# A change to a kernel

A Trainium2 kernel in Tile for eight cores. Each change is traced through the code before it is run; then its result is given, and at the end why.

## The inputs

From the reference program:

~~~python
kernel_name = 'mk_adaln_d1_jaxref_r8_9622e4'
~~~

The reference program's inputs, by name, type and shape, before any split over the cores:

~~~text
L0_attn_input: bfloat16 [8, 512, 128]
L0_attn_qkv: bfloat16 [128, 3, 16, 64]
L0_attn_q_bias: bfloat16 [16, 64]
L0_attn_positional: bfloat16 [32, 16, 64]
L0_attn_out_kernel: bfloat16 [1024, 128]
L0_attn_out_bias: bfloat16 [128]
L0_ffn_Wg: bfloat16 [128, 16]
L0_ffn_bg: bfloat16 [16]
L0_ffn_W1: bfloat16 [16, 128, 512]
L0_ffn_b1: bfloat16 [16, 512]
L0_ffn_W2: bfloat16 [16, 512, 128]
L0_ffn_b2: bfloat16 [16, 128]
L0_c: bfloat16 [8, 128]
L0_wmod: bfloat16 [128, 768]
~~~

## The kernel

This version passes the check below.

~~~python
import contextlib
import numpy as np
import ml_dtypes
import concourse.bass as bass
import concourse.tile as tile
from concourse import mybir
from concourse.kernels.custom_comms.operand import DstId, remote_transfer
from concourse.libnrt import PhysicalAddress, get_dma_mask_from_physical, logical_to_physical_core_id
BF = mybir.dt.bfloat16
F16 = mybir.dt.float16
F32 = mybir.dt.float32
I32 = mybir.dt.int32
ALU = mybir.AluOpType
AF = mybir.ActivationFunctionType
AX = mybir.AxisListType
S, D, NH, HS, NF = 512, 128, 16, 64, 32
NE, HID, CAP = 16, 512, 256
NT = 4
SLOT = 32
NOV = 15
NSLOT = 1024
QS = float((3.0 * D * HS * NH) ** -0.25)
OS = float((NH * HS * D) ** -0.25)
KAPPA = float(np.sqrt(2.0) * NF ** -0.5 * HS ** -0.5)
MAGIC = 12582912.0
OFF = [0, 512, 896, 1152]
UNITS = [[0], [1], [2, 3]]
def input_shard_spec():
    b = ("core_a", "core_b", "hbm")
    return {"L0_attn_input": (b, None, None), "L0_c": (b, None)}
def _tables():
    pos = np.arange(S, dtype=np.float64)[:, None]
    idx = np.arange(NF)[None, :]
    ang = pos * 1250 ** (-(idx // 2 * 2) / NF)
    sn, cs = np.sin(ang).T, np.cos(ang).T
    even = (np.arange(NF) % 2 == 0)[:, None]
    key = np.where(even, sn, cs)
    t1 = np.where(even, -cs, cs) * (KAPPA * QS)
    t2 = sn * (KAPPA * QS)
    one = np.ones((64, S))
    ta = np.concatenate([one, t1, t2])
    tb = np.concatenate([t1, t2, one])
    swap = np.zeros((128, 32))
    swap[np.arange(32), np.arange(32) ^ 1] = 1
    small = np.concatenate([np.eye(128), swap, np.triu(np.ones((128, 128)), 1)], axis=1)
    bf = ml_dtypes.bfloat16
    return small.astype(bf), np.concatenate([ta, tb], axis=1).astype(bf), np.concatenate([key, key]).astype(bf)
def kernel(tc, ins, outs):
    nc = tc.nc
    V, A, G, T, SY = nc.vector, nc.scalar, nc.gpsimd, nc.tensor, nc.sync
    out = outs[0]
    pid = G.partition_id()
    tabs = _tables()
    smalld = nc.inline_tensor(tabs[0], name="tsmall")
    rotd = nc.inline_tensor(tabs[1], name="trot")
    keyd = nc.inline_tensor(tabs[2], name="tkey")
    with (
        tc.tile_pool(name="sb", bufs=1) as sb,
        tc.tile_pool(name="wk", bufs=2) as wk,
        contextlib.ExitStack() as stack,
    ):
        ps = stack.enter_context(tc.tile_pool(name="ps", bufs=1, space=bass.MemoryType.PSUM))
        def pS():
            return ps.tile([128, 2, 512], F32, name="pS", tag="S", bufs=2)
        def pSb():
            return ps.tile([128, 512], BF, name="pSb", tag="S", bufs=2)
        def pO(shape=(128, 512), dt=F32):
            return ps.tile(list(shape), dt, name="pO", tag="O", bufs=1)
        def pT(dt=F32, n=512):
            return ps.tile([128, n], dt, name="pT", tag="T", bufs=3)
        def tl(shape, dt, name):
            return sb.tile(shape, dt, name=name)
        warm = tl([128, 512], BF, "warm")
        V.memset(warm[:], 1.0)
        ones = warm[:, 0:128]
        scr = tl([128, 1], F32, "scr")
        A.activation(scr[:], warm[:, 0:1], AF.Exp)
        x = tl([128, NT, D], BF, "x")
        SY.dma_start(out=x[:], in_=ins["L0_attn_input"][0].rearrange("(t p) d -> p t d", p=128))
        cT = tl([128, 1], BF, "cT")
        A.dma_start(out=cT[:], in_=ins["L0_c"][:, :].rearrange("o d -> d o"))
        tab = tl([128, 288], BF, "tab")
        SY.dma_start(out=tab[:], in_=smalld[:, :])
        wmod = tl([128, 768], BF, "wmod")
        A.dma_start(out=wmod[:], in_=ins["L0_wmod"][:, :])
        qkv = tl([128, 3, 1024], BF, "qkv")
        def ldqkv(i):
            SY.dma_start(out=qkv[:, i, :], in_=ins["L0_attn_qkv"][:, i].rearrange("d n h -> d (n h)"))
        ldqkv(0)
        posn = tl([32, 1024], BF, "posn")
        A.dma_start(out=posn[:], in_=ins["L0_attn_positional"][:, :, :].rearrange("f n h -> f (n h)"))
        qbr = tl([8, 128], BF, "qbr")
        A.dma_start(out=qbr[:], in_=ins["L0_attn_q_bias"][:, :].rearrange("(g a) h -> g (a h)", a=2))
        ldqkv(1)
        rot = tl([128, 2, 512], BF, "rot")
        SY.dma_start(out=rot[:].rearrange("p a b -> p (a b)"), in_=rotd[:, :])
        NK = 3
        KA = [tl([128, 512], BF, f"KA{s}") for s in range(NK)]
        KB = [tl([128, 512], BF, f"KB{s}") for s in range(NK)]
        for s in range(NK):
            SY.dma_start(out=KA[s][64:128, :], in_=keyd[:, :])
            SY.dma_start(out=KB[s][0:64, :], in_=keyd[:, :])
            if s == 0:
                ldqkv(2)
        xr = tl([128, NT, D], BF, "xr")
        ob = tl([128, D], BF, "ob")
        wo = tl([128, 8, D], BF, "wo")
        wg = tl([128, NE], BF, "wg")
        bg = tl([1, NE], BF, "bg")
        b1 = tl([128, HID], BF, "b1")
        G.memset(b1[:], 0.0)
        b2 = tl([NE, D], BF, "b2")
        w1 = tl([128, NE, 512], BF, "w1")
        w2 = tl([128, NE, 4, D], BF, "w2")
        def ldlate(g):
            if g == 0:
                SY.dma_start(out=ob[:], in_=ins["L0_attn_out_bias"][:].unsqueeze(0).to_broadcast([128, D]))
                SY.dma_start(out=wo[:], in_=ins["L0_attn_out_kernel"][:, :].rearrange("(g p) d -> p g d", p=128))
            elif g == 1:
                SY.dma_start(out=xr[:], in_=ins["L0_attn_input"][0].rearrange("(p t) d -> p t d", t=NT))
                SY.dma_start(out=wg[:], in_=ins["L0_ffn_Wg"][:, :])
                SY.dma_start(out=bg[:], in_=ins["L0_ffn_bg"][:].unsqueeze(0))
            elif g == 2:
                for k in range(4):
                    SY.dma_start(out=b1[32 * k:32 * k + NE, :], in_=ins["L0_ffn_b1"][:, :])
                SY.dma_start(out=b2[:], in_=ins["L0_ffn_b2"][:, :])
        def ldw(i):
            e0 = (i % 4) * 4
            if i < 4:
                SY.dma_start(out=w1[:, e0:e0 + 4, :], in_=ins["L0_ffn_W1"][e0:e0 + 4].rearrange("e d h -> d e h"))
            else:
                SY.dma_start(out=w2[:, e0:e0 + 4].rearrange("p e a b -> p e (a b)"), in_=ins["L0_ffn_W2"][e0:e0 + 4].rearrange("e (p c) d -> p e (c d)", c=4))
        ident = tab[:, 0:128]
        swap = tab[:, 128:160]
        triS = tab[:, 160:288]
        V1 = tl([128, NT, NH, 65], BF, "V1")
        G.memset(V1[:, :, :, 64:65], 1.0)
        onesf = tl([128, 16], F32, "onesf")
        G.memset(onesf[:], 1.0)
        half = tl([128, NT], F32, "half")
        G.memset(half[:], -0.5)
        fb = tl([1, 1], F32, "fb")
        G.memset(fb[:], 255.5)
        ioi = tl([128, NSLOT], I32, "ioi")
        G.iota(ioi[:], pattern=[[1, NSLOT]], base=0, channel_multiplier=0)
        pidi = tl([128, 8], I32, "pidi")
        G.iota(pidi[:], pattern=[[128, 8]], base=0, channel_multiplier=1)
        def moments(src, nm, mid=None, rs=None, fill=None):
            st = wk.tile([128, NT, 6], F32, name="st" + nm, tag="lnst")
            mv = wk.tile([128, NT, 2], F32, name="mv" + nm, tag="lnmv")
            if rs is None:
                rs = tl([128, NT], F32, "rs" + nm)
            ve = wk.tile([128, NT], F32, name="ve" + nm, tag="lnve")
            def stat(t):
                V.bn_stats(st[:, t, :], src(t))
            def aggr(t):
                V.bn_aggr(mv[:, t, :], st[:, t, :])
            def power(h):
                c = slice(2 * h, 2 * h + 2)
                V.tensor_scalar(ve[:, c], mv[:, c, 1], 1e-5, None, op0=ALU.add)
                G.tensor_tensor(rs[:, c], ve[:, c], half[:, c], op=ALU.pow)
            stat(0)
            stat(1)
            if mid is not None:
                mid()
            stat(2)
            aggr(0)
            aggr(1)
            stat(3)
            power(0)
            if fill is not None:
                fill()
            aggr(2)
            aggr(3)
            power(1)
            return mv, rs
        ET = mybir.EngineType
        man = tc.manual_schedule(engines={ET.PE, ET.Activation, ET.DVE, ET.Pool, ET.SP})
        man.__enter__()
        pw0 = pS()
        for _ in range(7):
            T.matmul(pw0[:, 0, :], lhsT=ones, rhs=warm[:], start=True, stop=True)
        th = tl([128, 1], F32, "th")
        A.activation(th[:], cT[:], AF.Tanh, scale=0.5)
        xh = tl([128, NT, D], BF, "xh")
        pidmi = tl([128, 1], I32, "pidmi")
        sl = tl([128, 1], F32, "sl")
        sil = tl([128, 1], BF, "sil")
        def silu():
            V.tensor_scalar(sl[:], th[:], 1.0, 0.5, op0=ALU.add, op1=ALU.mult)
            V.tensor_tensor(sil[:], sl[:], cT[:], op=ALU.mult)
        mva, rsa = moments(lambda t: x[:, t, :], "a", fill=silu)
        pm = pT()
        for k in range(6):
            T.matmul(pm[:, k:k + 1], lhsT=wmod[:, k * 128:(k + 1) * 128], rhs=sil[:], start=True, stop=True)
        modc = tl([128, 6], F32, "modc")
        ca1 = tl([128, 2], F32, "ca1")
        def xhat(t):
            V.tensor_scalar(xh[:, t, :], x[:, t, :], mva[:, t, 0:1], rsa[:, t:t + 1], op0=ALU.subtract, op1=ALU.mult)
        V.tensor_scalar(pidmi[:], pidi[:, 0:1], 31, None, op0=ALU.bitwise_and)
        xhat(0)
        xhat(1)
        V.tensor_copy(modc[:], pm[:, 0:6])
        xhat(2)
        xhat(3)
        V.tensor_scalar(ca1[:, 0:1], modc[:, 1:2], 1.0, None, op0=ALU.add)
        V.tensor_scalar(ca1[:, 1:2], modc[:, 4:5], 1.0, None, op0=ALU.add)
        WQ = [tl([128, 8, 128], BF, f"WQ{ab}") for ab in range(2)]
        wqv = qkv[:, 0, :].rearrange("p (g a c) -> p g a c", a=2, c=64)
        G.tensor_copy(WQ[0][:, :, 0:64], wqv[:, :, 0, :])
        G.tensor_copy(WQ[1][:, :, 64:128], wqv[:, :, 1, :])
        iof = tl([128, NSLOT], F16, "iof")
        io16 = tl([128, 16], F32, "io16")
        rev16 = tl([128, 16], F32, "rev16")
        e32 = tl([128, 16], F32, "e32")
        e32m = tl([128, 16], F32, "e32m")
        pidf = tl([128, 8], F32, "pidf")
        E = tl([128, NSLOT], BF, "E")
        lmask = tl([128, 16], F32, "lmask")
        identh = tl([128, 128], F16, "identh")
        ctx = tl([128, 16], F32, "ctx")
        sbc = tl([128, 1], BF, "sbc")
        cvec = tl([128, 16], F32, "cvec")
        pidm = tl([128, 1], F32, "pidm")
        rmask = tl([128, 8], F32, "rmask")
        G.tensor_copy(iof[:, 0:512], ioi[:, 0:512])
        G.tensor_copy(iof[:, 512:1024], ioi[:, 512:1024])
        G.tensor_copy(io16[:], ioi[:, 0:16])
        G.tensor_scalar(rev16[:], io16[:], -1.0, 16.0, op0=ALU.mult, op1=ALU.add)
        G.tensor_scalar(e32[:], io16[:], 32.0, -1.0, op0=ALU.mult, op1=ALU.add)
        G.tensor_scalar(e32m[:], io16[:], 32.0, -480.0, op0=ALU.mult, op1=ALU.add)
        G.tensor_copy(pidf[:], pidi[:])
        G.tensor_copy(pidm[:], pidmi[:])
        G.tensor_scalar(E[:, 0:512].rearrange("p (a b) -> p a b", b=SLOT), io16[:].unsqueeze(2).to_broadcast([128, 16, SLOT]), pidm[:, 0:1], None, op0=ALU.is_equal)
        G.memset(lmask[:, 0:8], 1.0)
        G.memset(lmask[:, 8:16], 0.0)
        G.tensor_copy(rmask[:], lmask[:, bass.ds(8 - pid, 8)])
        G.memset(ctx[:, 0:1], 0.0)
        ptq = pO((128, 1024), BF)
        wqT = tl([128, 8, 128], BF, "wqT")
        for g in range(8):
            T.transpose(ptq[:, g * 128:(g + 1) * 128], qkv[:, 0, g * 128:(g + 1) * 128], ident)
        A.copy(wqT[:, 0:4, :].rearrange("p a b -> p (a b)"), ptq[:, 0:512])
        ptp = pT(BF, 512)
        for g in range(8):
            T.transpose(ptp[:, g * 64:g * 64 + 32], posn[:, g * 128:(g + 1) * 128], ident[0:32, 0:32])
            T.transpose(ptp[:, g * 64 + 32:g * 64 + 64], posn[:, g * 128:(g + 1) * 128], swap[0:32, :])
        posT = tl([128, 8, 64], BF, "posT")
        A.copy(posT[:].rearrange("p a b -> p (a b)"), ptp[:])
        ptr = pT(BF, 512)
        for t in range(NT):
            T.transpose(ptr[:, t * 128:(t + 1) * 128], xh[:, t, :], ident)
        V.tensor_copy(wqT[:, 4:8, :].rearrange("p a b -> p (a b)"), ptq[:, 512:1024])
        hT = tl([128, S], BF, "hT")
        V.tensor_scalar(hT[:], ptr[:], ca1[:, 0:1], modc[:, 0:1], op0=ALU.mult, op1=ALU.add)
        pw = [pS(), pS()]
        for ab in range(2):
            r = slice(ab * 64, ab * 64 + 64)
            for g in range(8):
                T.matmul(pw[ab][:, 0, g * 64:(g + 1) * 64], lhsT=wqT[r, g, :], rhs=posT[r, g, :], start=True, stop=True)
        pqb = pT(BF, 512)
        T.transpose(pqb[:, 0:8], qbr[:], ident[0:8, 0:8])
        qbc = tl([128, 8], BF, "qbc")
        V.tensor_copy(qbc[:], pqb[:, 0:8])
        A.copy(WQ[0][:, :, 64:128], pw[0][:, 0, :].rearrange("p (g c) -> p g c", g=8))
        V.tensor_copy(WQ[1][:, :, 0:64], pw[1][:, 0, :].rearrange("p (g c) -> p g c", g=8))
        bc = tl([128, 2, 8], F32, "bc")
        def qbias():
            V.tensor_scalar(bc[0:64, 0, :], qbc[0:64, :], 1.0 / QS, None, op0=ALU.mult)
            V.tensor_scalar(bc[64:128, 1, :], qbc[64:128, :], 1.0 / QS, None, op0=ALU.mult)
            pcb = pO()
            for g in range(8):
                T.matmul(pcb[64:128, g:g + 1], lhsT=posT[0:64, g, :], rhs=qbc[0:64, g:g + 1], start=True, stop=True)
                T.matmul(pcb[0:64, 8 + g:9 + g], lhsT=posT[64:128, g, :], rhs=qbc[64:128, g:g + 1], start=True, stop=True)
            V.tensor_scalar(bc[64:128, 0, :], pcb[64:128, 0:8], 1.0 / QS, None, op0=ALU.mult)
            V.tensor_scalar(bc[0:64, 1, :], pcb[0:64, 8:16], 1.0 / QS, None, op0=ALU.mult)
        KSC = QS * QS / 8.0
        def proj_v(t, hf, eng):
            pv_ = pT()
            T.matmul(pv_[:], lhsT=hT[:, t * 128:(t + 1) * 128], rhs=qkv[:, 2, hf * 512:(hf + 1) * 512], start=True, stop=True)
            eng(V1[:, t, hf * 8:(hf + 1) * 8, 0:64], pv_[:].rearrange("p (n h) -> p n h", h=64))
        def proj_q1(g, ab):
            pq = pT()
            T.matmul(pq[:], lhsT=WQ[ab][:, g, :], rhs=hT[:], start=True, stop=True)
            q = wk.tile([128, S], BF, name=f"Q{ab}", tag=f"Q{ab}", bufs=2)
            V.scalar_tensor_tensor(q[:], pq[:], bc[:, ab, g:g + 1], rot[:, ab, :], op0=ALU.add, op1=ALU.mult)
            return q
        def proj_k(g, direct):
            s = g % NK
            pk = pT()
            T.matmul(pk[:], lhsT=qkv[:, 1, g * 128:(g + 1) * 128], rhs=hT[:], start=True, stop=True)
            if direct:
                A.mul(KA[s][0:64, :], pk[0:64, :], KSC)
                A.mul(KB[s][64:128, :], pk[64:128, :], KSC)
            else:
                k2 = wk.tile([128, S], BF, name="k2", tag="k2", bufs=2)
                A.mul(k2[:], pk[:], KSC)
                SY.dma_start(out=KA[s][0:64, :], in_=k2[0:64, :])
                SY.dma_start(out=KB[s][64:128, :], in_=k2[64:128, :])
        oT = tl([128, 8, S], BF, "oT")
        rinv = tl([128, 8, NT, 2], F32, "rinv")
        def newPT():
            return wk.tile([128, 2, 1280], BF, name="PT", tag="PT", bufs=2)
        def score_unit(g, Q, PT, u, negm=None):
            K = (KA[g % NK], KB[g % NK])
            sp = pS()
            n = 0
            for j in u:
                w = S - 128 * j
                for ab in range(2):
                    T.matmul(sp[:, ab, n:n + w], lhsT=K[ab][:, j * 128:(j + 1) * 128], rhs=Q[ab][:, j * 128:S], start=True, stop=negm is None)
                    if negm is not None:
                        T.matmul(sp[:, ab, n:n + w], lhsT=ident[0:2, ab:ab + 1].to_broadcast([2, 128]), rhs=negm[:, j * 128:S], start=False, stop=True)
                n += w
            o0 = OFF[u[0]]
            A.activation(PT[:, :, o0:o0 + n], sp[:, :, 0:n], AF.Exp)
            for j in u:
                blk = PT[:, :, OFF[j]:OFF[j] + 128]
                G.affine_select(blk, blk, pattern=[[0, 2], [1, 128]], compare_op=ALU.is_ge, fill=0.0, base=0, channel_multiplier=-1)
        def newON():
            return wk.tile([128, NT, 128], BF, name="oN", tag="oN", bufs=2)
        def pv_half(g, PT, oN, b, tag="O"):
            o = ps.tile([128, 2, 2, 65], F32, name="pv", tag=tag, bufs=2 if tag == "S" else 1)
            for ii in range(2):
                i = 2 * b + ii
                for ab in range(2):
                    for j in range(i + 1):
                        c0 = OFF[j] + (i - j) * 128
                        T.matmul(o[:, ii, ab, :], lhsT=PT[:, ab, c0:c0 + 128], rhs=V1[:, j, 2 * g + ab, :], start=(j == 0), stop=(j == i))
            norm_half(rinv[:, g, 2 * b:2 * b + 2, :], o, oN, b)
        def norm_half(ri, o, oN, b):
            V.reciprocal(ri, o[:, :, :, 64])
            dst = oN[:, 2 * b:2 * b + 2, :].rearrange("p i (a h) -> p i a h", a=2)
            V.tensor_tensor(dst, o[:, :, :, 0:64], ri.unsqueeze(3).to_broadcast([128, 2, 2, 64]), op=ALU.mult)
        def transp(g, oN, engs):
            pt = pT(BF, 512)
            n = len(engs)
            for h in range(n):
                i0, i1 = h * NT // n, (h + 1) * NT // n
                for i in range(i0, i1):
                    T.transpose(pt[:, i * 128:(i + 1) * 128], oN[:, i, :], ident)
                dst = oT[:, g, i0 * 128:i1 * 128]
                engs[h](dst, pt[:, i0 * 128:i1 * 128])
        def gates_a():
            pg = pT()
            for i, k in enumerate((2, 5)):
                T.matmul(pg[:, i * 128:(i + 1) * 128], lhsT=sil[:].to_broadcast([128, 128]), rhs=wmod[:, k * 128:(k + 1) * 128], start=True, stop=True)
            A.copy(graw[:], pg[:, 0:256])
        graw = tl([128, 256], F32, "graw")
        gsg = tl([128, 256], F32, "gsg")
        gmag = tl([128, 256], F32, "gmag")
        gab = tl([128, 2, 128], F32, "gab")
        wos = tl([128, 8, D], BF, "wos")
        gas = tl([128, D], F32, "gas")
        gob = tl([128, D], F32, "gob")
        gobh = tl([128, D], BF, "gobh")
        gb2 = tl([33, D], BF, "gb2")
        G.memset(gb2[:], 0.0)
        gsteps = [
            lambda: G.tensor_scalar(gsg[:], graw[:], 0.0, 2.0, op0=ALU.is_ge, op1=ALU.mult),
            lambda: G.tensor_scalar(gsg[:], gsg[:], -1.0, None, op0=ALU.add),
            lambda: G.tensor_tensor(gmag[:], graw[:], gsg[:], op=ALU.mult),
            lambda: G.tensor_scalar(gmag[:], gmag[:], 0.25, None, op0=ALU.max),
            lambda: G.tensor_tensor(gab[:].rearrange("p a b -> p (a b)"), gmag[:], gsg[:], op=ALU.mult),
            lambda: G.tensor_scalar(gas[:], gab[:, 0, :], QS * OS, None, op0=ALU.mult),
            lambda: G.tensor_tensor(wos[:, 0:4], wo[:, 0:4], gas[:].unsqueeze(1).to_broadcast([128, 4, D]), op=ALU.mult),
            lambda: G.tensor_tensor(wos[:, 4:8], wo[:, 4:8], gas[:].unsqueeze(1).to_broadcast([128, 4, D]), op=ALU.mult),
            lambda: G.tensor_tensor(gob[:], gab[:, 0, :], ob[:], op=ALU.mult),
            lambda: G.tensor_copy(gobh[:], gob[:]),
            lambda: (G.tensor_copy(gb2[0:1, :], gob[0:1, :]), G.tensor_tensor(gb2[32:33, :], gob[32:33, :], gobh[32:33, :], op=ALU.subtract)),
            lambda: G.tensor_copy(sbc[:], modc[:, 3:4]),
            lambda: G.tensor_copy(identh[:], ident),
            lambda: G.tensor_scalar(wgs[:], wg[:], ca1[:, 1:2], None, op0=ALU.mult),
            lambda: G.tensor_copy(wgsb[:], wgs[:]),
        ]
        wgs = tl([128, NE], F32, "wgs")
        wgsb = tl([128, NE], BF, "wgsb")
        wgc = tl([128, NE], BF, "wgc")
        def router_consts():
            pcv = pT()
            T.matmul(pcv[:, 0:16], lhsT=sbc[:].to_broadcast([128, 128]), rhs=wg[:], start=True, stop=False, skip_group_check=True)
            T.matmul(pcv[:, 0:16], lhsT=ones[0:1, :], rhs=bg[:], start=False, stop=True, skip_group_check=True)
            T.matmul(pcv[:, 16:32], lhsT=ones, rhs=wgsb[:], start=False, stop=True, skip_group_check=True)
            V.tensor_copy(cvec[:], pcv[:, 0:16])
            V.scalar_tensor_tensor(wgc[:], pcv[:, 16:32], -1.0 / D, wgs[:], op0=ALU.mult, op1=ALU.add)
        def gstep(n):
            for _ in range(n):
                if gsteps:
                    gsteps.pop(0)()
        proj_k(0, True)
        qbias()
        Qn = [proj_q1(0, 0), proj_q1(0, 1)]
        proj_k(1, False)
        PTs, oNs = {}, {}
        for g in range(7):
            Q = Qn
            Qn = [None, None]
            PTs[g] = newPT()
            score_unit(g, Q, PTs[g], UNITS[0])
            gstep(g > 1)
            if g >= 1:
                oNs[g - 1] = newON()
                pv_half(g - 1, PTs[g - 1], oNs[g - 1], 0)
            if g < 7:
                Qn[0] = proj_q1(g + 1, 0)
            if g >= 2:
                transp(g - 2, oNs[g - 2], [V.tensor_copy])
            elif g == 0:
                proj_v(0, 0, V.tensor_copy)
            score_unit(g, Q, PTs[g], UNITS[1])
            gstep(g > 1)
            if g < 7:
                Qn[1] = proj_q1(g + 1, 1)
            score_unit(g, Q, PTs[g], UNITS[2])
            if g >= 1:
                pv_half(g - 1, PTs[g - 1], oNs[g - 1], 1)
            if g == 0:
                proj_v(1, 0, A.copy)
            if g < 6:
                proj_k(g + 2, False)
            if g == 0:
                proj_v(2, 0, V.tensor_copy)
                proj_v(3, 0, A.copy)
            if 1 <= g < 5:
                proj_v(g - 1, 1, A.copy if g % 2 == 0 else V.tensor_copy)
            if g == 1:
                gates_a()
            if g == 6:
                router_consts()
            gstep(g > 0)
            if g:
                ldw(g - 1)
            ldlate(g)
        def residual(hs=(0, 1)):
            for h in hs:
                T.matmul(py[h][:, 0:256], lhsT=ident, rhs=xr[:, 2 * h:2 * h + 2, :].rearrange("p a b -> p (a b)"), start=True, stop=False, skip_group_check=True)
                T.matmul(py[h][:, 0:256].rearrange("p (a b) -> p a b", b=D), lhsT=ones[0:33, :], rhs=gb2[:].unsqueeze(1).to_broadcast([33, 2, D]), start=False, stop=False, skip_group_check=True)
        def pyt(t):
            return py[t // 2][:, (t % 2) * 128:(t % 2 + 1) * 128]
        def outproj(lhs, w, last=False):
            for t in range(NT):
                T.matmul(pyt(t), lhsT=lhs.rearrange("p (q t) -> p t q", t=NT)[:, t, :], rhs=w, start=False, stop=last, skip_group_check=True)
        def oproj(g):
            outproj(oT[:, g, :], wos[:, g, :], g == 7)
        x1 = tl([128, NT, D], F32, "x1")
        xh2 = tl([128, NT, D], BF, "xh2")
        PTs[7] = newPT()
        score_unit(7, Qn, PTs[7], UNITS[0])
        gstep(30)
        oNs[6] = newON()
        pv_half(6, PTs[6], oNs[6], 0)
        score_unit(7, Qn, PTs[7], UNITS[1])
        transp(5, oNs[5], [V.tensor_copy])
        py = [pT(), pT()]
        residual((0,))
        score_unit(7, Qn, PTs[7], UNITS[2])
        residual((1,))
        allx = [tl([128, 8, 2, D], BF, f"allx{k}") for k in range(2)]
        for k in range(2):
            A.mul(allx[k][:].rearrange("p (a r) t d -> p a (r t d)", a=4), warm[:].unsqueeze(1).to_broadcast([128, 4, 512]), 0.0)
        pv_half(6, PTs[6], oNs[6], 1)
        ldw(6)
        ldw(7)
        oNs[7] = newON()
        pv_half(7, PTs[7], oNs[7], 0, "S")
        oproj(0)
        transp(6, oNs[6], [V.tensor_copy])
        oproj(1)
        pv_half(7, PTs[7], oNs[7], 1, "S")
        def transp7(h):
            pt = pSb()
            for i in range(2 * h, 2 * h + 2):
                T.transpose(pt[:, i * 128:(i + 1) * 128], oNs[7][:, i, :], ident)
            V.tensor_copy(oT[:, 7, h * 256:(h + 1) * 256], pt[:, h * 256:(h + 1) * 256])
        for g in range(2, 6):
            oproj(g)
        transp7(0)
        transp7(1)
        oproj(6)
        rv = rinv[:].rearrange("p a b c -> p (a b c)")
        ok1 = tl([128, 64], F32, "ok1")
        G.tensor_scalar(ok1[:], rv, 1e-30, None, op0=ALU.is_ge)
        ok2 = tl([128, 64], F32, "ok2")
        G.tensor_scalar(ok2[:], rv, 1e25, None, op0=ALU.is_le)
        ok = tl([128, 64], BF, "ok")
        G.tensor_tensor(ok[:], ok1[:], ok2[:], op=ALU.mult)
        pf = pO()
        T.matmul(pf[0:1, 0:64], lhsT=ones[:, 0:1], rhs=ok[:], start=True, stop=True)
        bad64 = tl([1, 64], F32, "bad64")
        bad = tl([1, 1], I32, "bad")
        badf = tl([1, 1], F32, "badf")
        A.activation(bad64[:], pf[0:1, 0:64], AF.Relu, scale=-2.0, bias=fb[:], accum_out=badf[:])
        A.copy(bad[:], badf[:])
        oproj(7)
        xb = tl([128, NT, D], BF, "xb")
        nmr = tl([128, NT], F32, "nmr")
        ngm = tl([128, NT], F32, "ngm")
        rs2 = tl([128, NT], F32, "rs2")
        h2T = tl([128, S], BF, "h2T")
        lgs = tl([128, NT * 16], F32, "lgs")
        def ln2():
            def cpx(h):
                A.copy(xb[:, 2 * h:2 * h + 2, :].rearrange("p a b -> p (a b)"), py[h][:, 0:256])
            cpx(1)
            mv, rs = moments(pyt, "b", lambda: cpx(0), rs2)
            ptr2 = pSb()
            for t in (2, 3, 0, 1):
                T.transpose(ptr2[:, t * 128:(t + 1) * 128], xb[:, t, :], ident)
            A.copy(h2T[:], ptr2[:])
            pl = pO()
            for t in range(NT):
                T.matmul(pl[:, t * 16:(t + 1) * 16], lhsT=h2T[:, t * 128:(t + 1) * 128], rhs=wgc[:], start=True, stop=True)
            A.copy(lgs[:], pl[:, 0:64])
            V.tensor_scalar(ngm[:], mv[:, :, 0], -1.0, None, op0=ALU.mult)
        ln2()
        man.__exit__(None, None, None)
        flag = nc.values_load(bad[0:1, 0:1], min_val=0, max_val=20000)
        with tc.If(flag > 0):
            negmask = tl([128, 128], BF, "negmask")
            G.memset(negmask[:], 0.0)
            G.affine_select(negmask[:], negmask[:], pattern=[[-1, 128]], compare_op=ALU.is_ge, fill=-1e30, base=0, channel_multiplier=1)
            residual()
            bcs = tl([128, 2], F32, "bcs")
            oTs = tl([128, S], BF, "oTs")
            mx8 = tl([128, NT, 2], BF, "mx8")
            negm = tl([2, S], BF, "negm")
            with tc.For_i(0, 8, 1) as g:
                K = (KA[0], KB[0])
                pk = pT()
                T.matmul(pk[:], lhsT=qkv[:, 1, bass.ds(g * 128, 128)], rhs=hT[:], start=True, stop=True)
                A.mul(KA[0][0:64, :], pk[0:64, :], KSC)
                V.tensor_scalar(KB[0][64:128, :], pk[64:128, :], KSC, None, op0=ALU.mult)
                V.tensor_copy(bcs[:], bc[:, :, bass.ds(g, 1)].rearrange("p a b -> p (a b)"))
                Q = []
                for ab in range(2):
                    pq = pT()
                    T.matmul(pq[:], lhsT=WQ[ab][:, bass.ds(g, 1), :].rearrange("p a b -> p (a b)"), rhs=hT[:], start=True, stop=True)
                    q = wk.tile([128, S], BF, name=f"Q{ab}", tag=f"Q{ab}", bufs=2)
                    V.scalar_tensor_tensor(q[:], pq[:], bcs[:, ab:ab + 1], rot[:, ab, :], op0=ALU.add, op1=ALU.mult)
                    Q.append(q)
                for i in range(NT):
                    sp = pS()
                    n = (i + 1) * 128
                    for ab in range(2):
                        T.matmul(sp[:, ab, 0:n], lhsT=Q[ab][:, i * 128:n], rhs=K[ab][:, 0:n], start=True, stop=False)
                        T.matmul(sp[:, ab, i * 128:n], lhsT=ident, rhs=negmask[:], start=False, stop=True)
                    V.tensor_reduce(mx8[:, i, :], sp[:, :, 0:n], axis=AX.X, op=ALU.max)
                pn = pO((128, 512), BF)
                for i in range(NT):
                    T.transpose(pn[0:2, i * 128:(i + 1) * 128], mx8[:, i, :], ident)
                V.tensor_scalar(negm[:], pn[0:2, :], -1.0, None, op0=ALU.mult)
                PT = newPT()
                for u in UNITS:
                    score_unit(0, Q, PT, u, negm)
                oN = newON()
                for b in range(2):
                    o = pO((128, 2, 2, 65))
                    for ii in range(2):
                        i = 2 * b + ii
                        for ab in range(2):
                            for j in range(i + 1):
                                c0 = OFF[j] + (i - j) * 128
                                T.matmul(o[:, ii, ab, :], lhsT=PT[:, ab, c0:c0 + 128], rhs=V1[:, j, bass.ds(g * 2 + ab, 1), :].rearrange("p a b -> p (a b)"), start=(j == 0), stop=(j == i))
                    norm_half(rinv[:, 0, 2 * b:2 * b + 2, :], o, oN, b)
                pt = pT(BF, 512)
                for i in range(NT):
                    T.transpose(pt[:, i * 128:(i + 1) * 128], oN[:, i, :], ident)
                V.tensor_copy(oTs[:], pt[:])
                outproj(oTs[:], wos[:, bass.ds(g, 1), :].rearrange("p a b -> p (a b)"))
            ln2()
        man = tc.manual_schedule(engines={ET.PE, ET.Activation, ET.DVE, ET.Pool, ET.SP})
        man.__enter__()
        pwr = pS()
        for _ in range(5):
            T.matmul(pwr[:, 0, :], lhsT=ones, rhs=warm[:], start=True, stop=True)
        L = tl([128, NT, 16], F32, "L")
        G.tensor_tensor(nmr[:], ngm[:], rs2[:], op=ALU.mult)
        V.tensor_tensor(L[:], lgs[:].rearrange("p (a b) -> p a b", b=16), rs2[:].unsqueeze(2).to_broadcast([128, NT, 16]), op=ALU.mult)
        V.tensor_tensor(L[:], L[:], cvec[:].unsqueeze(1).to_broadcast([128, NT, 16]), op=ALU.add)
        for t in range(NT):
            A.activation(xh2[:, t, :], pyt(t), AF.Identity, bias=nmr[:, t:t + 1], scale=rs2[:, t:t + 1])
        mx = tl([128, NT], F32, "mx")
        V.tensor_reduce(mx[:], L[:], axis=AX.X, op=ALU.max)
        tie = tl([128, NT, 16], F32, "tie")
        Dl = tl([128, NT, 16], F32, "Dl")
        V.tensor_tensor(Dl[:], L[:], mx[:].unsqueeze(2).to_broadcast([128, NT, 16]), op=ALU.subtract)
        V.scalar_tensor_tensor(tie[:], Dl[:], 0.0, rev16[:].unsqueeze(1).to_broadcast([128, NT, 16]), op0=ALU.is_ge, op1=ALU.mult)
        mt = tl([128, NT], F32, "mt")
        V.tensor_reduce(mt[:], tie[:], axis=AX.X, op=ALU.max)
        oh = tl([128, NT, 16], BF, "oh")
        V.tensor_tensor(oh[:], tie[:], mt[:].unsqueeze(2).to_broadcast([128, NT, 16]), op=ALU.is_equal)
        Ex = tl([128, NT, 16], F32, "Ex")
        A.activation(Ex[:], Dl[:], AF.Exp)
        gs = tl([128, NT], F32, "gs")
        V.tensor_reduce(gs[:], Ex[:], axis=AX.X, op=ALU.add)
        gt = tl([128, NT], F32, "gt")
        V.reciprocal(gt[:], gs[:])
        for h in range(2):
            A.copy(x1[:, 2 * h:2 * h + 2, :].rearrange("p a b -> p (a b)"), py[h][:, 0:256])
        pr = pO()
        pn_ = pS()[:, 0, :]
        for j in range(NT):
            T.matmul(pn_[:, 0:16], lhsT=ones, rhs=oh[:, j, :], start=(j == 0), stop=(j == NT - 1))
        for j in range(NT):
            T.matmul(pr[:, 0:64].rearrange("p (a b) -> p a b", b=16), lhsT=triS, rhs=oh[:, j, :].unsqueeze(1).to_broadcast([128, NT, 16]), start=(j == 0), stop=False, skip_group_check=True)
        for j in range(NT):
            T.matmul(pr[:, j * 16:64].rearrange("p (a b) -> p a b", b=16), lhsT=ident, rhs=oh[:, j, :].unsqueeze(1).to_broadcast([128, NT - j, 16]), start=False, stop=(j == NT - 1), skip_group_check=True)
        pwr = pS()
        for _ in range(4):
            T.matmul(pwr[:, 0, :], lhsT=ones, rhs=warm[:], start=True, stop=True)
        n1 = tl([128, 16], I32, "n1")
        V.tensor_scalar(n1[:], pn_[:, 0:16], 1.0, -1.0, op0=ALU.max, op1=ALU.add)
        te = tl([128, 16], I32, "te")
        V.tensor_scalar(te[:], n1[:], 5, None, op0=ALU.arith_shift_right)
        V.tensor_tensor_scan(ctx[:, 1:16], onesf[:, 0:15], te[:, 0:15], 0.0, op0=ALU.mult, op1=ALU.add)
        cnt = tl([128, 16], F32, "cnt")
        A.copy(cnt[:], pn_[:, 0:16])
        rk = tl([128, NT, 16], F32, "rk")
        prv = pr[:, 0:64].rearrange("p (a b) -> p a b", b=16)
        A.copy(rk[:], prv)
        d2 = tl([128, NT, 16], F32, "d2")
        V.tensor_tensor(d2[:], prv, e32[:].unsqueeze(1).to_broadcast([128, NT, 16]), op=ALU.add)
        ba = tl([128, 16], F32, "ba")
        V.scalar_tensor_tensor(ba[:], ctx[:], float(SLOT), e32m[:], op0=ALU.mult, op1=ALU.subtract)
        cmp = tl([128, 16, 15], F32, "cmp")
        V.tensor_tensor(cmp[:], ctx[:, 1:16].unsqueeze(1).to_broadcast([128, 16, 15]), io16[:].unsqueeze(2).to_broadcast([128, 16, 15]), op=ALU.is_le)
        d1 = tl([128, NT, 16], F32, "d1")
        V.scalar_tensor_tensor(d1[:], prv, 32.5, ba[:].unsqueeze(1).to_broadcast([128, NT, 16]), op0=ALU.is_gt, op1=ALU.mult)
        tef = tl([128, 16], I32, "tef")
        with nc.allow_low_precision(reason="integer counts"):
            V.tensor_reduce(tef[:], cmp[:], axis=AX.X, op=ALU.add)
        V.tensor_tensor(d1[:], d1[:], d2[:], op=ALU.add)
        V.tensor_tensor(d1[:], d1[:], oh[:], op=ALU.mult)
        dest = tl([128, NT], F32, "dest")
        V.tensor_reduce(dest[:], d1[:], axis=AX.X, op=ALU.add)
        wov1 = tl([128, NOV, 512], BF, "wov1")
        wov2 = tl([128, NOV, 4, D], BF, "wov2")
        def dyn(eng, u0, u1):
            regs = [eng.alloc_register(f"te{i}") for i in range(u0, u1)]
            eng.load(regs, tef[0:1, u0:u1])
            return [eng.snap(r, min_val=0, max_val=NE - 1) for r in regs]
        def cp1(fn, v, u):
            fn(wov1[:, u, :], w1[:, bass.ds(v, 1), :].rearrange("p a b -> p (a b)"))
        def cp2(fn, v, u):
            fn(wov2[:, u].rearrange("p a b -> p (a b)"), w2[:, bass.ds(v, 1)].rearrange("p e a b -> p (e a b)"))
        every = tl([128, 8, 16], F32, "every")
        sps = list(range(0, 8))
        evs = dyn(SY, 0, 15)
        for u in sps:
            SY.dma_start(out=wov1[:, u, :], in_=ins["L0_ffn_W1"][bass.ds(evs[u], 1)].rearrange("e d h -> d (e h)"))
        for u in range(8):
            SY.dma_start(out=wov2[:, u].rearrange("p a b -> p (a b)"), in_=ins["L0_ffn_W2"][bass.ds(evs[u], 1)].rearrange("e (p c) d -> p (e c d)", c=4))
        eva = dyn(A, 8, 12)
        cp1(A.copy, eva[0], 8)
        desth = tl([128, NT], F16, "desth")
        G.tensor_copy(desth[:], dest[:])
        sel = tl([128, 2, NT, 512], BF, "sel")
        for hf in range(2):
            for t in range(NT):
                V.tensor_scalar(sel[:, hf, t, :], iof[:, hf * 512:(hf + 1) * 512], dest[:, t:t + 1], None, op0=ALU.is_equal)
            if hf == 1:
                V.tensor_scalar(E[:, 512:1024].rearrange("p (a b) -> p a b", b=SLOT), tef[:].unsqueeze(2).to_broadcast([128, 16, SLOT]), pidm[:, 0:1], None, op0=ALU.is_equal)
        evg = dyn(G, 11, 15)
        tcc = tc.collective(replica_groups=[list(range(8))], shared_outs=[every[:]], sems=1)
        cc = tcc.__enter__()
        cc.remote_dma_broadcast_einops(every[:], cnt[:], remote_sem=cc.sems[0], repeat="R p f -> S p R f")
        for u in range(11, 15):
            cp1(G.tensor_copy, evg[u - 11], u)
        xs = tl([128, NSLOT], BF, "xs")
        hh = tl([128, 4, NSLOT], BF, "hh")
        y = tl([128, 8, D], BF, "y")
        gbb = gab[:, 1, :].unsqueeze(1).to_broadcast([128, 4, D])
        def ebc(hf, n0, n1):
            return E[0:16, hf * 512 + n0 * SLOT:hf * 512 + n1 * SLOT]
        def hcs(ap, hc):
            return ap.rearrange("p (q c) -> p c q", c=4)[:, hc, :]
        def b1mm(dst, hf):
            for hc in range(4):
                r = slice(32 * hc, 32 * hc + 32)
                T.matmul(dst[hc], lhsT=hcs(b1[r, :], hc), rhs=E[r, hf * 512:(hf + 1) * 512], start=True, stop=False, skip_group_check=True)
        def relu(k, dst, src):
            if k:
                A.activation(dst, src, AF.Relu)
            else:
                V.tensor_scalar(dst, src, 0.0, None, op0=ALU.max)
        def sort(hf):
            px = pB(4 + hf)
            for t in range(NT):
                T.matmul(px[:], lhsT=xh2[:, t, :], rhs=sel[:, hf, t, :], start=(t == 0), stop=(t == NT - 1))
            A.activation(xs[:, hf * 512:(hf + 1) * 512], px[:], AF.Identity, bias=modc[:, 3:4], scale=ca1[:, 1:2])
        def ffn2(hf, ks):
            n = 4 // len(ks)
            p = [pB(k) for k in ks]
            for s in range(4):
                s_ = s % n
                T.matmul(p[s // n][:, s_ * 128:(s_ + 1) * 128], lhsT=ebc(hf, 4 * s, 4 * s + 4), rhs=b2[:], start=(s_ == 0), stop=False, skip_group_check=True)
            for hc in range(4):
                for s in range(4):
                    s_ = s % n
                    for c in range(4):
                        u = 4 * s + c
                        if hf and u >= NOV:
                            continue
                        w = (wov2 if hf else w2)[:, u, hc, :]
                        c0 = hf * 512 + u * SLOT
                        T.matmul(p[s // n][c * 32:(c + 1) * 32, s_ * 128:(s_ + 1) * 128], lhsT=hh[:, hc, c0:c0 + SLOT], rhs=w, start=False, stop=(hc == 3), skip_group_check=True, tile_position=(0, c * 32))
            for k in range(len(ks)):
                V.tensor_tensor(y[:, hf * 4 + k * n:hf * 4 + k * n + n, :], p[k][:, 0:n * 128].rearrange("p (a b) -> p a b", b=128), gbb[:, 0:n], op=ALU.mult)
        P2 = tl([128, 8, S], BF, "P2")
        db = tl([128, S], F16, "db")
        def p2(s):
            V.tensor_scalar(P2[:, s, :], db[:], pidf[:, s:s + 1], None, op0=ALU.is_equal)
        stack.close()
        pt8 = stack.enter_context(tc.tile_pool(name="pt8", bufs=1, space=bass.MemoryType.PSUM))
        def pB(k):
            return pt8.tile([128, 512], F32, name=f"pB{k}", tag=f"b{k}", bufs=1)
        bank = [pB(k)[:] for k in range(4)]
        b1mm(bank, 0)
        pdb = pB(6)
        for t in range(NT):
            T.matmul(pdb[:, t * 128:(t + 1) * 128], lhsT=desth[:, t:t + 1].to_broadcast([128, 128]), rhs=identh[:], start=True, stop=True)
        A.copy(db[:], pdb[:])
        sort(0)
        sort(1)
        cp1(A.copy, eva[1], 9)
        cp1(A.copy, eva[2], 10)
        for s in range(4):
            p2(s)
        for hc in range(4):
            for u in range(16):
                T.matmul(bank[hc][:, u * SLOT:(u + 1) * SLOT], lhsT=hcs(w1[:, u, :], hc), rhs=xs[:, u * SLOT:(u + 1) * SLOT], start=False, stop=True, skip_group_check=True)
            relu(hc % 2, hh[:, hc, 0:512], bank[hc])
        bankd = [pB(k)[:] for k in range(4, 8)]
        b1mm(bankd, 1)
        evv = dyn(V, 8, 15)
        for u in range(8, 12):
            cp2(V.tensor_copy, evv[u - 8], u)
        for u in range(12, 15):
            cp2(G.tensor_copy, evg[u - 11], u)
        cc.wait_inc(cc.sems[0], 16, acquire=[every[:]])
        tcc.__exit__(None, None, None)
        ffn2(0, [1])
        for hc in range(4):
            for u in range(NOV):
                T.matmul(bankd[hc][:, u * SLOT:(u + 1) * SLOT], lhsT=hcs(wov1[:, u, :], hc), rhs=xs[:, 512 + u * SLOT:512 + (u + 1) * SLOT], start=False, stop=True, skip_group_check=True)
            relu(hc % 2, hh[:, hc, 512:512 + NOV * SLOT], bankd[hc][:, 0:NOV * SLOT])
        pz = [pB(2), pB(3)]
        def unsort(hf, i):
            for s in range(4 * hf, 4 * hf + 4):
                T.matmul(pz[i // 2][:, (i % 2) * 128:(i % 2 + 1) * 128], lhsT=P2[:, s, i * 128:(i + 1) * 128], rhs=y[:, s, :], start=(i % 2 == 0 and s == 0), stop=(s == 7), skip_group_check=True)
        em = tl([128, 8, 16], F32, "em")
        base = tl([128, 16], F32, "base")
        gp = tl([128, NT, 16], F32, "gp")
        gpos = tl([128, NT], F32, "gpos")
        gk = tl([128, NT], F32, "gk")
        V.tensor_tensor(em[:], every[:], rmask[:].unsqueeze(2).to_broadcast([128, 8, 16]), op=ALU.mult)
        p2(4)
        V.tensor_reduce(base[:], em[:].rearrange("p r e -> p e r"), axis=AX.X, op=ALU.add)
        p2(5)
        V.tensor_tensor(gp[:], rk[:], base[:].unsqueeze(1).to_broadcast([128, NT, 16]), op=ALU.add)
        p2(6)
        V.tensor_tensor(gp[:], gp[:], oh[:], op=ALU.mult)
        p2(7)
        V.tensor_reduce(gpos[:], gp[:], axis=AX.X, op=ALU.add)
        V.scalar_tensor_tensor(gk[:], gpos[:], float(CAP), gt[:], op0=ALU.is_le, op1=ALU.mult)
        unsort(0, 0)
        unsort(0, 1)
        ffn2(1, [0, 1])
        unsort(0, 2)
        unsort(0, 3)
        fin = [tl([128, 2, D], BF, f"fin{k}") for k in range(2)]
        for k in range(2):
            unsort(1, 2 * k)
            unsort(1, 2 * k + 1)
            for i in range(2 * k, 2 * k + 2):
                V.scalar_tensor_tensor(fin[k][:, i % 2, :], pz[k][:, (i % 2) * 128:(i % 2 + 1) * 128], gk[:, i:i + 1], x1[:, i, :], op0=ALU.mult, op1=ALU.add)
        man.__exit__(None, None, None)
        with tc.collective(replica_groups=[list(range(8))], shared_outs=[allx[0][:], allx[1][:]], sems=2) as cc:
            for arm in tc.SwitchCoreId([ET.Pool], n=512):
                me, lg = int(arm) % 128, arm.logical
                rank = lg % 8
                phys = [logical_to_physical_core_id(lg - rank + r, arm.node_id_4, trn_type="TRN2") for r in range(8)]
                root = PhysicalAddress.from_phys(phys[0], node_id=arm.node_id_4)
                for k in range(2):
                    cc.remote_dma_fused([
                        remote_transfer(
                            dst_ids=[DstId(rid=root.rid, pnc=root.pnc)],
                            dma_engine_mask=get_dma_mask_from_physical(me, phys[0]),
                            remote_sem=cc.sems[k].sem,
                            src=fin[k][:].rearrange("p t d -> p (t d)"),
                            dst=allx[k][:, rank].rearrange("p t d -> p (t d)"),
                        )
                    ])
                if rank == 0:
                    total = sum(bin(get_dma_mask_from_physical(p, phys[0])).count("1") for p in phys)
                    for k in range(2):
                        cc.wait_inc(cc.sems[k], total, acquire=[allx[k][:]])
            for k in range(2):
                SY.dma_start(out=out[:, :, :].rearrange("b (p k t) d -> k p b t d", k=2, t=2)[k], in_=allx[k][:])
~~~

## The check

Each version is built for the chip and then run in the instruction-level simulator with its race detector on. The run must end, and the outputs must be finite and agree with the reference within bounds. A version can fail by a data race, a semaphore race, a deadlock, NaN or inf, wrong values, a read of memory that it has not written, or a refusal by the build. The simulator fills memory that was never written with NaN and refuses most reads of bytes that still belong to an earlier tile. Tile gives a tile its slot at its first write; tiles of one tag take their slots in the order in which the code first writes them, while other ready work may be reordered; a deadlock over slots is found when the kernel is built. The race detector takes semaphore waits and drains, with what follows from them, as order. Queue order serves between TensorE's matmuls and transposes, except in the row-tile case below; on another engine it does not order a compute instruction's write after an earlier compute instruction's read, whatever the distance. It also counts as data races, when nothing orders them, two engines on one PSUM bank and 32-partition quadrant, reads included; two matmuls from different row tiles of one tiling mode into one bank and quadrant; and two Pool instructions in which different Q7 cores both read or both write the same 16 partitions, the cores being counted from each operand's start partition. A wait on an engine's compute instruction covers its earlier compute instructions. Most reads of SBUF or PSUM bytes last written under another tensor's name are refused, padding included.

## Change 1, to the kernel above

~~~diff
--- before.py
+++ after.py
@@ -223,19 +223,6 @@
         cvec = tl([128, 16], F32, "cvec")
         pidm = tl([128, 1], F32, "pidm")
         rmask = tl([128, 8], F32, "rmask")
-        G.tensor_copy(iof[:, 0:512], ioi[:, 0:512])
-        G.tensor_copy(iof[:, 512:1024], ioi[:, 512:1024])
-        G.tensor_copy(io16[:], ioi[:, 0:16])
-        G.tensor_scalar(rev16[:], io16[:], -1.0, 16.0, op0=ALU.mult, op1=ALU.add)
-        G.tensor_scalar(e32[:], io16[:], 32.0, -1.0, op0=ALU.mult, op1=ALU.add)
-        G.tensor_scalar(e32m[:], io16[:], 32.0, -480.0, op0=ALU.mult, op1=ALU.add)
-        G.tensor_copy(pidf[:], pidi[:])
-        G.tensor_copy(pidm[:], pidmi[:])
-        G.tensor_scalar(E[:, 0:512].rearrange("p (a b) -> p a b", b=SLOT), io16[:].unsqueeze(2).to_broadcast([128, 16, SLOT]), pidm[:, 0:1], None, op0=ALU.is_equal)
-        G.memset(lmask[:, 0:8], 1.0)
-        G.memset(lmask[:, 8:16], 0.0)
-        G.tensor_copy(rmask[:], lmask[:, bass.ds(8 - pid, 8)])
-        G.memset(ctx[:, 0:1], 0.0)
         ptq = pO((128, 1024), BF)
         wqT = tl([128, 8, 128], BF, "wqT")
         for g in range(8):
@@ -262,12 +249,14 @@
         T.transpose(pqb[:, 0:8], qbr[:], ident[0:8, 0:8])
         qbc = tl([128, 8], BF, "qbc")
         V.tensor_copy(qbc[:], pqb[:, 0:8])
-        A.copy(WQ[0][:, :, 64:128], pw[0][:, 0, :].rearrange("p (g c) -> p g c", g=8))
-        V.tensor_copy(WQ[1][:, :, 0:64], pw[1][:, 0, :].rearrange("p (g c) -> p g c", g=8))
+        def wq_evac(fn, ab, g0):
+            fn(WQ[ab][:, g0:g0 + 4, 64 - 64 * ab:128 - 64 * ab], pw[ab][:, 0, g0 * 64:(g0 + 4) * 64].rearrange("p (g c) -> p g c", g=4))
+        wq_evac(A.copy, 0, 0)
+        wq_evac(V.tensor_copy, 1, 0)
         bc = tl([128, 2, 8], F32, "bc")
         def qbias():
-            V.tensor_scalar(bc[0:64, 0, :], qbc[0:64, :], 1.0 / QS, None, op0=ALU.mult)
-            V.tensor_scalar(bc[64:128, 1, :], qbc[64:128, :], 1.0 / QS, None, op0=ALU.mult)
+            G.tensor_scalar(bc[0:64, 0, :], qbc[0:64, :], 1.0 / QS, None, op0=ALU.mult)
+            G.tensor_scalar(bc[64:128, 1, :], qbc[64:128, :], 1.0 / QS, None, op0=ALU.mult)
             pcb = pO()
             for g in range(8):
                 T.matmul(pcb[64:128, g:g + 1], lhsT=posT[0:64, g, :], rhs=qbc[0:64, g:g + 1], start=True, stop=True)
@@ -370,6 +359,7 @@
             lambda: (G.tensor_copy(gb2[0:1, :], gob[0:1, :]), G.tensor_tensor(gb2[32:33, :], gob[32:33, :], gobh[32:33, :], op=ALU.subtract)),
             lambda: G.tensor_copy(sbc[:], modc[:, 3:4]),
             lambda: G.tensor_copy(identh[:], ident),
+            lambda: G.tensor_scalar(E[:, 0:512].rearrange("p (a b) -> p a b", b=SLOT), io16[:].unsqueeze(2).to_broadcast([128, 16, SLOT]), pidm[:, 0:1], None, op0=ALU.is_equal),
             lambda: G.tensor_scalar(wgs[:], wg[:], ca1[:, 1:2], None, op0=ALU.mult),
             lambda: G.tensor_copy(wgsb[:], wgs[:]),
         ]
@@ -388,8 +378,22 @@
                 if gsteps:
                     gsteps.pop(0)()
         proj_k(0, True)
+        wq_evac(A.copy, 0, 4)
         qbias()
+        G.tensor_copy(iof[:, 0:512], ioi[:, 0:512])
+        G.tensor_copy(iof[:, 512:1024], ioi[:, 512:1024])
+        G.tensor_copy(io16[:], ioi[:, 0:16])
+        G.tensor_scalar(rev16[:], io16[:], -1.0, 16.0, op0=ALU.mult, op1=ALU.add)
+        G.tensor_scalar(e32[:], io16[:], 32.0, -1.0, op0=ALU.mult, op1=ALU.add)
+        G.tensor_scalar(e32m[:], io16[:], 32.0, -480.0, op0=ALU.mult, op1=ALU.add)
+        G.tensor_copy(pidf[:], pidi[:])
+        G.tensor_copy(pidm[:], pidmi[:])
+        G.memset(lmask[:, 0:8], 1.0)
+        G.memset(lmask[:, 8:16], 0.0)
+        G.tensor_copy(rmask[:], lmask[:, bass.ds(8 - pid, 8)])
+        G.memset(ctx[:, 0:1], 0.0)
         Qn = [proj_q1(0, 0), proj_q1(0, 1)]
+        wq_evac(V.tensor_copy, 1, 4)
         proj_k(1, False)
         PTs, oNs = {}, {}
         for g in range(7):
~~~

### Trace

1. The diff, hunk by hunk.
   - Hunk 1 removes thirteen Pool instructions after `rmask = tl(...)`: the writes of `iof`, `io16`, `rev16`, `e32`, `e32m`, `pidf`, `pidm`, `E[:, 0:512]`, `lmask`, `rmask` and `ctx[:, 0:1]`.
   - Hunk 2 splits the two evacuations of `pw[0]` and `pw[1]` (PSUM tag `S`) into halves over `g` through `wq_evac`; only half 0 stays in place. It also moves the first two `bc` writes in `qbias` from V to G.
   - Hunk 3 inserts one lambda, the `E[:, 0:512]` write, into `gsteps` between `identh` and `wgs`.
   - Hunk 4 adds `wq_evac(A.copy, 0, 4)` after `proj_k(0, True)`, puts the other twelve Pool instructions after `qbias()`, and adds `wq_evac(V.tensor_copy, 1, 4)` after the first two `proj_q1` calls.

2. Moved constants: does any reader now come before its writer? `iof` is first read by the `sel` comparisons, `rev16` by `tie`, `e32` by `d2`, `e32m` by `ba`, `pidf` by `p2`, `rmask` by `em`, and `ctx[:, 0:1]` by `ba`. All of these lie after the `tc.If`. `io16` and `pidm` are read by the `E` lambda, which is popped inside the `g` loop, after hunk 4's block. `lmask` is written in both halves before the `rmask` copy reads it, each Pool instruction covering all 128 partitions, so core k serves the same partitions throughout. Every one of these bytes still has its writer first in the code, and Tile adds the waits. Closed.

3. The halves of `wq_evac`. For `ab=0` the destination columns are `64 - 0 : 128 - 0`, that is 64:128; for `ab=1` they are 0:64. Those match the removed lines. With `g0=0` the PSUM source is columns 0:256, with `g0=4` it is 256:512, each viewed as 4 by 64, equal to the destination `[128, 4, 64]`. Together they cover the original.
   Is any group read before its half is written? `proj_q1(0, 1)` comes before `wq_evac(V.tensor_copy, 1, 4)` but reads `WQ[1][:, 0, :]`, group 0, in the first half. Group 4 is first read when loop trip 3 calls `proj_q1(4, 0)`, well afterwards. Closed by the index.

4. Slots of tag `S`. Could the late evacuation block a slot for ever? `pw` holds both buffers of `S`. The next `pS()` is in `score_unit(0, ...)`, after both late halves on their queues. Nothing between needs `S`: `proj_k` and `proj_q1` use tag `T`, `qbias` uses tag `O`. A late half waits only for the `pw` matmuls, already issued. No cycle there.

5. `qbias` on Pool. `G.tensor_scalar(bc[0:64, 0, :], qbc[0:64, :], ...)` has SBUF operands only; the Trainium skill's page on PSUM bars GpSimd from PSUM, and `qbc` is the SBUF copy. The second instruction starts at partition 64, so counting cores from the start partition puts cores 0 to 3 on 64:128 where the first has them on 0:64. The two do not share partitions of `bc` or of `qbc`, so they do not collide with each other. V writes the complementary halves from `pcb`, and readers of `bc` on V follow with Tile's waits. No race appears.

6. `gsteps`. The list had 15 entries and now has 16. Numbered from 0: 0 and 1 `gsg`, 2 and 3 `gmag`, 4 `gab`, 5 `gas`, 6 and 7 `wos`, 8 `gob`, 9 `gobh`, 10 `gb2`, 11 `sbc`, 12 `identh`, 13 `E`, 14 `wgs`, 15 `wgsb`. The question is whether each consumer still comes after the pop it needs.
   The loop has `gstep(g > 1)` twice per trip, and `gstep(g > 0)` once near the trip's end.
   - g=0: 0 pops, total 0.
   - g=1: the first two calls give `range(False)`, the last gives 1, total 1.
   - g=2: three pops, total 4.
   - g=3: total 7. g=4: total 10. g=5: total 13.
   - g=6: one after `UNITS[0]` (entry 13, `E`), one after `UNITS[1]` (entry 14, `wgs`), total 15. The third call comes later.

7. The consumer in trip 6. The order at the end of the trip is `if g == 6: router_consts()` and then `gstep(g > 0)`. So `router_consts` is traced with 15 entries popped. In the old list those 15 were everything, ending with `wgsb` as entry 14, exactly in time. In the new list the fifteenth pop is `wgs`, and `lambda: G.tensor_copy(wgsb[:], wgs[:])` is still in the list.
   `router_consts` issues `T.matmul(pcv[:, 16:32], lhsT=ones, rhs=wgsb[:], ...)`. Does anything else write `wgsb`? It is created by `wgsb = tl([128, NE], BF, "wgsb")`; its only writer is that lambda. No memset touches it. `sbc` (entry 11) and `wgs` (entry 14) are ready, so `wgsb` is the one operand missing.

8. Could Tile's ordering put the write ahead of the matmul? Dependencies follow the order in which code is traced: the read comes first, so the later `G.tensor_copy(wgsb[:], ...)` would be ordered as a write after that read. Besides, the pop comes from the `gstep(g > 0)` below the call. Nothing makes the matmul wait for the write. It reads 128 by 16 bf16 of a tile that no instruction has written.

9. What follows from that read. The tile receives its slot at its first write, so at the matmul the bytes have no contents under the name `wgsb`. Were they merely filled, they would be NaN and would flow through `pcv[:, 16:32]` into `wgc` and the logits. The refusal of the unwritten read comes before any such flow. The alternatives are a complaint by the builder about a read of a tile with no slot, or a wait that never ends; the printed lines do not show which.

10. Other `gsteps` consumers. `residual((0,))` reads `gb2`, entry 10, popped in trip 5 at the latest. `E` and `identh` are needed after the If. These hold.

11. Weighing. Steps 2 to 5 close on indices, names and operand memories. Step 7 leaves a certain fault on every schedule: the inserted lambda delays `wgsb` by one pop, past the `router_consts` matmul that reads it. The forecast is a failure by a read of memory never written, with NaN or a build-time refusal as lesser possibilities.

Verdict before the run: it reads memory that it has not written, or goes out of bounds (chance of passing: 3 in 100).

### Result

The version read memory that it had not written, or went out of bounds.

~~~text
concourse.bass_interp.WorkerFailure: Worker process crashed during simulation: 1 (exit code 1), 2 (exit code 1), 3 (exit code 1), 4 (exit code 1), 5 (exit code 1), 6 (exit code 1), 7 (exit code 1), 8 (exit code 1)
Worker 1 raised RuntimeError: Attempt to read data for sbuf tensor wgsb_306 (id: 81) accessed memory that's uninitialized
(The other workers' errors are in this exception's `raised`, and on stderr.)
~~~

## Trying a fix

Step 7 found this fault: all eight workers crashed, and worker 1's message names `wgsb_306`, the `rhs` of the `pcv[:, 16:32]` matmul. Only 15 of 16 `gsteps` entries precede `router_consts`; the inserted `E` lambda must queue behind `wgsb`, since `E` is needed only after the `tc.If`.

~~~diff
--- before.py
+++ after.py
@@ -360,7 +360,7 @@
             lambda: G.tensor_copy(sbc[:], modc[:, 3:4]),
             lambda: G.tensor_copy(identh[:], ident),
-            lambda: G.tensor_scalar(E[:, 0:512].rearrange("p (a b) -> p a b", b=SLOT), io16[:].unsqueeze(2).to_broadcast([128, 16, SLOT]), pidm[:, 0:1], None, op0=ALU.is_equal),
             lambda: G.tensor_scalar(wgs[:], wg[:], ca1[:, 1:2], None, op0=ALU.mult),
             lambda: G.tensor_copy(wgsb[:], wgs[:]),
+            lambda: G.tensor_scalar(E[:, 0:512].rearrange("p (a b) -> p a b", b=SLOT), io16[:].unsqueeze(2).to_broadcast([128, 16, SLOT]), pidm[:, 0:1], None, op0=ALU.is_equal),
         ]
         wgs = tl([128, NE], F32, "wgs")
~~~

The fifteenth pop, after `UNITS[1]` in trip 6, is again `wgsb`, so `router_consts` reads written bytes. The sixteenth, `E`, is popped at that trip's end, long before `b1mm`, and its inputs `io16` and `pidm` are written before the loop. No space changes. The remaining risk is a fault the first one hid, in the split evacuations or the Pool halves of `qbias`; their indices and order hold, so a pass is likely. Chance of passing: 92 in 100.

The patched version passed the check.

The run confirms that restoring `wgsb` to the fifteenth pop suffices in the simulator; the patched version was not run on a chip. The patch cures the fault and writes no explicit wait into the code. It gives up only the `E` write's place before `wgs`, and keeps that write in `gsteps`. Tracing trip 6's `gstep(g > 0)` before `router_consts()` would also mend it. The split evacuations and Pool `bc` writes passed together, untested singly.

## Why change 1 failed

Tile derives its dependencies from the accesses in the order in which the code traces them, so outside a run-time loop a write traced after a read cannot feed it. That rule decides the case. Before the change the list of deferred steps was exactly as long as the number of pops ahead of the consumer, which protected the read with no pop to spare. A chip would be harmed too: the matmul would take whatever bytes stand in that slot, and `wgc` and the routing logits would follow from them.

The trace in hindsight. The forecast was right, and by the real cause. Steps 6 and 7 decided it, and their totals hold when recounted. Step 9 left open whether the failure would be a builder's complaint, a hang or an unwritten read; the message settles it as an uninitialized read found in simulation. The patched version keeps the moved Pool constants, the split evacuations and the Pool `bc` writes, and it passes the check, which agrees with the closings of steps 2 to 5.

To carry over. When an entry is added to a list of deferred steps popped at fixed places, count the pops made before each consumer and compare with the new position of the step that writes its operand.
